# Embedding lookup, pairwise feature dot products and a three-layer MLP

A Trainium2 kernel in raw Bass, and a series of changes to it. Each change is traced through the code, then its result is given.

The 2048 samples run as four slabs of four 128-sample tiles; GpSimd gathers 19 features per sample by indirect DMA, and eight tables stay on chip as `hi` and `lo` parts from which one-hot matmuls pick rows. Tensor transposes the gathered rows, Scalar assembles `eT`, and Tensor forms each sample's 27 by 27 dot products in the two `dots` banks, which Scalar copies into `z`. SP stores `z` to a DRAM scratch whose rows hold 40 columns, the first 13 repeated, and loads it back into `zT` with feature pairs on partitions. Tensor and Scalar run the three dense layers one slab behind, and the last slab is finished in three pieces, with Vector sharing the copies into `eT`. Semaphore counts order all engines and DMAs, with loop-dependent wait values in the steady slabs.

## The inputs

The reference program's inputs, by name, type and shape:

~~~text
dense_ctx: float32 [2048, 16]
ids: int32 [2048, 27]
tbl_0: float32 [12500, 128]
tbl_1: float32 [1250, 128]
tbl_2: float32 [1250, 128]
tbl_3: float32 [125000, 128]
tbl_4: float32 [1250, 128]
tbl_5: float32 [1000, 128]
tbl_6: float32 [12500, 128]
tbl_7: float32 [1250, 128]
tbl_8: float32 [1250, 128]
tbl_9: float32 [12500, 128]
tbl_10: float32 [1250, 128]
tbl_11: float32 [1000, 128]
tbl_12: float32 [12500, 128]
tbl_13: float32 [12500, 128]
tbl_14: float32 [1250, 128]
tbl_15: float32 [1000, 128]
tbl_16: float32 [12500, 128]
tbl_17: float32 [1000, 128]
tbl_18: float32 [1000, 128]
tbl_19: float32 [12500, 128]
tbl_20: float32 [1250, 128]
tbl_21: float32 [12500, 128]
tbl_22: float32 [1250, 128]
tbl_23: float32 [1250, 128]
tbl_24: float32 [1000, 128]
tbl_25: float32 [1000, 128]
tbl_26: float32 [1000, 128]
W_top1: float32 [367, 512]
b_top1: float32 [512]
W_top2: float32 [512, 256]
b_top2: float32 [256]
W_top3: float32 [256, 1]
~~~

## The kernel

This version passes the check below.

~~~python
import numpy as np
SAMPLES, DIM, FEATURES, DENSE = 2048, 128, 27, 16
TILE, TILES_PER_SLAB = 128, 4
SLAB = TILE * TILES_PER_SLAB
SLABS = SAMPLES // SLAB
GROUPS, GROUP = 4, 32
HALF = GROUP // 2
PICKED_ROWS = {5: 1000, 11: 1000, 15: 1000, 17: 1000, 18: 1000, 24: 1000, 25: 1000, 26: 1000}
PICKED = list(PICKED_ROWS)
GATHERED = [f for f in range(FEATURES) if f not in PICKED]
NP, NG = len(PICKED), len(GATHERED)
ORDER = GATHERED + PICKED
CHUNK = 125
CHUNKS = [PICKED_ROWS[f] // CHUNK for f in PICKED]
FIRST = [sum(CHUNKS[:k]) for k in range(NP)]
ALL = sum(CHUNKS)
SHIFTS = (FEATURES - 1) // 2
WRAPPED = FEATURES + SHIFTS
PARTS = 3
ANCHORS = FEATURES // PARTS
PAIRS = ANCHORS * SHIFTS
DENSE_IN = [8, 8, 0]
PART_ROWS = [PAIRS + d for d in DENSE_IN]
H1, H2 = 512, 256
H1C, H2C = H1 // 128, H2 // 128
PER_BANK = 4
BANKFULS = [GATHERED[a:a + PER_BANK] for a in range(0, NG, PER_BANK)]
NB = len(BANKFULS)
RING = 7
RAW = 2
RAW_SIZE = max(CHUNKS) * DIM
LAST_PIECES = [(0, 2), (2, 3), (3, 4)]
MLP = H1C + H2C + 1
TRIPS = [(s, 0, TILES_PER_SLAB) for s in range(SLABS - 1)] + [(SLABS - 1, a, b) for a, b in LAST_PIECES]
WHOLE = SLABS - 1
TURN, PICK, DOTS, LAYER = range(4)
def turn(tile, *banks):
    return [(TURN, tile, j) for j in banks]
def pick_of(*features):
    return [(PICK, 0, k) for k in features]
def dots_of(tile, *halves):
    return [(DOTS, tile, h) for h in halves]
def layer_of(*results, piece=None):
    return [(LAYER, piece, m) for m in results]
BANKS = range(NB)
BEFORE = -1
FIRST_STEPS = (turn(1, 0, 1) + dots_of(0, 0, 1) + turn(1, 2, 3, 4) + pick_of(0) + dots_of(1, 0, 1) + pick_of(1)
               + turn(2, *BANKS) + pick_of(2) + dots_of(2, 0) + pick_of(3) + dots_of(2, 1) + pick_of(4)
               + turn(3, *BANKS) + pick_of(5, 6) + dots_of(3, 0) + pick_of(7) + dots_of(3, 1))
STEPS = (turn(0, 0, 1) + pick_of(0) + turn(0, 2, 3, 4) + pick_of(1) + dots_of(0, 0, 1) + layer_of(0)
         + turn(1, 0, 1) + layer_of(1) + turn(1, 2, 3, 4) + pick_of(2) + dots_of(1, 0) + pick_of(3) + dots_of(1, 1)
         + turn(2, 0, 1) + layer_of(2) + turn(2, 2, 3, 4) + pick_of(4) + dots_of(2, 0) + layer_of(3) + pick_of(5)
         + dots_of(2, 1)
         + turn(3, 0, 1) + layer_of(4) + turn(3, 2, 3, 4) + pick_of(6) + dots_of(3, 0) + pick_of(7) + dots_of(3, 1)
         + layer_of(5, 6))
LAST_STEPS = (turn(0, *BANKS) + dots_of(0, 0, 1) + layer_of(0, 1)
              + turn(1, 0, 1) + layer_of(2) + turn(1, 2, 3, 4) + layer_of(3) + dots_of(1, 0) + layer_of(4)
              + dots_of(1, 1) + layer_of(5, 6)
              + turn(2, *BANKS) + dots_of(2, 0, 1) + layer_of(0, 1, 2, 3, 4, 5, piece=0)
              + turn(3, *BANKS) + layer_of(6, piece=0) + dots_of(3, 0, 1) + layer_of(*range(MLP), piece=1)
              + layer_of(*range(MLP), piece=2))
EARLY = 2
def first_layer_rows():
    rows = []
    dense = FEATURES * (FEATURES - 1) // 2
    for part in range(PARTS):
        for i in range(part * ANCHORS, (part + 1) * ANCHORS):
            for k in range(1, SHIFTS + 1):
                a, b = sorted((ORDER[i], ORDER[(i + k) % FEATURES]))
                rows.append(b * (b - 1) // 2 + a)
        rows += range(dense, dense + DENSE_IN[part])
        dense += DENSE_IN[part]
    return rows
def dense_by_trip(dense):
    tiles = dense.reshape(SLABS, TILES_PER_SLAB, GROUPS, GROUP, DENSE)
    return np.concatenate([tiles[s, a:b].transpose(3, 1, 0, 2).reshape(DENSE, -1) for s, a, b in TRIPS], axis=1)
def constants():
    ident = np.eye(128, dtype=np.float32)
    row_of = np.concatenate([n * np.arange(CHUNK)[:, None] + np.arange(n)[None, :] for n in CHUNKS], axis=1)
    spread = np.repeat(np.eye(NP, dtype=np.float32)[:, :, None], CHUNK, axis=2).reshape(NP, NP * CHUNK)
    return ident, row_of.astype(np.float32), np.ascontiguousarray(spread)
def build(nc, ids, picked_ids, tables, denseT, w1, b1, w2, b2, w3, ident_in, row_of_in, spread_in, out):
    from contextlib import ExitStack
    import concourse.bass as bass
    from concourse import mybir
    from concourse.alu_op_type import AluOpType as ALU
    F32, F16, F32R, I32, U32 = mybir.dt.float32, mybir.dt.float16, mybir.dt.float32r, mybir.dt.int32, mybir.dt.uint32
    ACT = mybir.ActivationFunctionType
    grams = nc.dram_tensor("grams", [FEATURES, WRAPPED, SLAB], F32, kind="Internal").ap()
    last_grams = [nc.dram_tensor(f"last_grams{i}", [FEATURES, WRAPPED, (b - a) * TILE], F32, kind="Internal").ap()
                  for i, (a, b) in enumerate(LAST_PIECES)]
    Q = SLAB // GROUPS
    ctx = ExitStack()
    with ctx:
        def sb(name, shape, dt=F32):
            return ctx.enter_context(nc.sbuf_tensor(name, shape, dt))
        def pb(name):
            return ctx.enter_context(nc.psum_tensor(name, [128, 512], F32))
        def sem(name):
            return ctx.enter_context(nc.semaphore(name))
        ident = sb("ident", [128, 128])
        row_of = sb("row_of", [CHUNK, ALL])
        spread = sb("spread", [NP, NP * CHUNK], F16)
        pids = sb("pids", [NP, SAMPLES], F16)
        index = sb("index", [128, TILES_PER_SLAB, FEATURES], I32)
        rows = sb("rows", [128, 2, NG, DIM])
        hi = sb("hi", [CHUNK, ALL * DIM], F32R)
        lo = sb("lo", [CHUNK, ALL * DIM], F32R)
        onehot = sb("onehot", [CHUNK, RING, SLAB], F32R)
        pickedT = sb("pickedT", [128, 2, NP, SLAB])
        eT = sb("eT", [128, TILE, FEATURES])
        z = sb("z", [128, FEATURES, Q])
        raw = z[:, :, :].rearrange("p j q -> p (j q)")
        zT = sb("zT", [max(PART_ROWS), PARTS, SLAB])
        w1s = sb("w1s", [max(PART_ROWS), PARTS, H1])
        w2s = sb("w2s", [128, H1C, H2])
        w3s = sb("w3s", [128, H2C])
        b1s = sb("b1s", [128, H1C])
        b2s = sb("b2s", [128, H2C])
        h1 = sb("h1", [128, H1C, SLAB])
        h2 = sb("h2", [128, H2C, SLAB])
        ys = sb("ys", [1, SLAB])
        spread_raw = zT[0:NP, :, :].rearrange("p a b -> p (a b)")[:, 0:NP * CHUNK]
        near = h2[0:CHUNK, :, :]
        pids_raw = h1[0:NP, :, :].rearrange("p a b -> p (a b)").bitcast(I32)
        turned = [pb(f"turned{k}") for k in range(2)]
        idb = [pb(f"idb{k}") for k in range(2)]
        pick = pb("pick")
        dots = [pb(f"dots{k}") for k in range(2)]
        layer = pb("layer")
        first_banks = [pick, layer]
        index_loaded = [sem(f"index_loaded{t}") for t in range(TILES_PER_SLAB)]
        gathered = [sem(f"gathered{k}") for k in range(2)]
        ident_loaded = sem("ident_loaded")
        small_loaded = sem("small_loaded")
        weights_loaded = sem("weights_loaded")
        raw_loaded = [sem(f"raw_loaded{k}") for k in range(RAW)]
        hi_split, lo_split = sem("hi_split"), sem("lo_split")
        ids_ready, ids_near, dots_cleared = sem("ids_ready"), sem("ids_near"), sem("dots_cleared")
        turned_filled, turned_copied = sem("turned_filled"), sem("turned_copied")
        vector_turned_copied = sem("vector_turned_copied")
        idb_filled = sem("idb_filled")
        onehot_ready, onehot_used = sem("onehot_ready"), sem("onehot_used")
        pick_copied, picked_placed = sem("pick_copied"), sem("picked_placed")
        dots_filled, dots_copied = sem("dots_filled"), sem("dots_copied")
        grams_stored, zT_loaded = sem("grams_stored"), sem("zT_loaded")
        layer_filled, layer_copied = sem("layer_filled"), sem("layer_copied")
        y_stored, table_in = sem("y_stored"), sem("table_in")
        waited = sem("waited")
        def raw_of(k):
            return raw[0:CHUNK, (k % RAW) * RAW_SIZE:(k % RAW) * RAW_SIZE + CHUNKS[k] * DIM]
        def table_of(k):
            return slice(FIRST[k] * DIM, (FIRST[k] + CHUNKS[k]) * DIM)
        def layer_place(trip, m):
            if not isinstance(trip, int) or trip < WHOLE:
                return layer, slice(0, SLAB)
            _, t0, t1 = TRIPS[trip]
            return [layer, pick, idb[0], idb[1]][(MLP * (trip - WHOLE) + m) % 4], slice(t0 * TILE, t1 * TILE)
        def shared(t, j):
            m = NB * t + j + 1
            return NB * TILES_PER_SLAB * WHOLE + (m + 1) // 2, m // 2
        def used_before(i):
            return i - RING if i >= RING else max(j for j in range(ALL) if j % RING == i) - ALL
        GRAM_STORES, ZT_LOADS = 2 * GROUPS, PARTS + 2
        block = ctx.enter_context(nc.Block())
        @block.gpsimd
        def _(pool):
            def slab(s, first):
                for t in range(TILES_PER_SLAB):
                    n = s * TILES_PER_SLAB + t
                    pool.wait_ge(index_loaded[t], 16 * (s + 1))
                    if not (first and t < 2):
                        pool.wait_ge(turned_filled, NB * (n - 1))
                    pool.sem_inc(waited, 1)
                    for a, f in enumerate(GATHERED):
                        pool.indirect_dma_start(
                            rows[:, t % 2, a, :], None, tables[f],
                            bass.IndirectOffsetOnAxis(ap=index[:, t, f:f + 1].bitcast(U32), axis=0),
                        ).then_inc(gathered[t % 2], 16)
            slab(0, True)
            with pool.Fori(1, SLABS) as s:
                slab(s, False)
        @block.sync
        def _(sp):
            by_tile = ids.rearrange("(n p) f -> p n f", p=TILE)
            tables_by_row = [tables[f].rearrange("(p c) d -> p (c d)", c=c) for f, c in zip(PICKED, CHUNKS)]
            for t in range(TILES_PER_SLAB):
                sp.dma_start(index[:, t, :], by_tile[:, t, :]).then_inc(index_loaded[t], 16)
                if t < RAW:
                    sp.dma_start(raw_of(t), tables_by_row[t]).then_inc(raw_loaded[t], 16)
            for k in range(RAW, NP):
                sp.wait_ge(hi_split, k - RAW + 1)
                sp.wait_ge(lo_split, k - RAW + 1)
                sp.dma_start(raw_of(k), tables_by_row[k]).then_inc(raw_loaded[k % RAW], 16)
            at = 0
            for part, r in enumerate(PART_ROWS):
                sp.dma_start(w1s[0:r, part, :], w1[at:at + r, :]).then_inc(weights_loaded, 16)
                at += r
            sp.dma_start(w2s[:, :, :], w2.rearrange("(c p) n -> p c n", p=128)).then_inc(weights_loaded, 16)
            sp.dma_start(w3s[:, :], w3).then_inc(weights_loaded, 16)
            sp.dma_start(b1s[:, :], b1).then_inc(weights_loaded, 16)
            sp.dma_start(b2s[:, :], b2).then_inc(weights_loaded, 16)
            def next_indices(s):
                for t in range(TILES_PER_SLAB):
                    sp.wait_ge(gathered[t % 2], 16 * NG * (2 * s + t // 2 + 1))
                    sp.sem_inc(waited, 1)
                    sp.dma_start(index[:, t, :], by_tile[:, bass.ds((s + 1) * TILES_PER_SLAB + t, 1), :]
                                 .rearrange("p n f -> p (n f)")).then_inc(index_loaded[t], 16)
            def pairs_to_partitions(trip, first):
                whole = not isinstance(trip, int) or trip < WHOLE
                s, t0, t1 = (trip, 0, TILES_PER_SLAB) if whole else TRIPS[trip]
                sp.wait_ge(dots_copied, 2 * (TILES_PER_SLAB * s + t1))
                sp.sem_inc(waited, 1)
                if not first:
                    sp.wait_ge(zT_loaded, 16 * ZT_LOADS * trip)
                to = grams if whole else last_grams[trip - WHOLE]
                n = (t1 - t0) * TILE
                each = n // GROUPS
                for g in range(GROUPS):
                    for at, width in ((0, FEATURES), (FEATURES, SHIFTS)):
                        sp.dma_start(to[:, at:at + width, g * each:(g + 1) * each],
                                     z[g * 32:g * 32 + FEATURES, 0:width, t0 * GROUP:t1 * GROUP])\
                          .then_inc(grams_stored, 16)
                if not first:
                    sp.wait_ge(layer_filled, MLP * ((trip if whole else WHOLE) - 1) + H1C)
                    sp.sem_inc(waited, 1)
                at = 0
                cols = slice(t0 * TILE, t1 * TILE)
                for part, d in enumerate(DENSE_IN):
                    if d:
                        sp.dma_start(zT[PAIRS:PAIRS + d, part, cols], denseT[at:at + d, bass.ds(s * SLAB + t0 * TILE, n)])\
                          .then_inc(zT_loaded, 16)
                        at += d
                sp.wait_ge(grams_stored, 16 * GRAM_STORES * (trip + 1))
                for part in range(PARTS):
                    i = part * ANCHORS
                    src = bass.AP(to.tensor, (i * WRAPPED + i + 1) * n, [[(WRAPPED + 1) * n, ANCHORS], [n, SHIFTS], [1, n]])
                    sp.dma_start(zT[0:PAIRS, part, cols], src).then_inc(zT_loaded, 16)
            def store_y(trip):
                whole = not isinstance(trip, int) or trip < WHOLE
                s, t0, t1 = (trip, 0, TILES_PER_SLAB) if whole else TRIPS[trip]
                sp.wait_ge(layer_copied, MLP * (trip + 1))
                sp.sem_inc(waited, 1)
                dst = out[bass.ds(s * SLAB + t0 * TILE, (t1 - t0) * TILE), :]
                sp.dma_start(dst.rearrange("(t g q) o -> o g t q", g=GROUPS, q=GROUP),
                             ys[:, t0 * TILE:t1 * TILE].rearrange("o (g t q) -> o g t q", g=GROUPS, q=GROUP))\
                  .then_inc(y_stored, 16)
            next_indices(0)
            pairs_to_partitions(0, True)
            with sp.Fori(1, SLABS - 1) as s:
                next_indices(s)
                pairs_to_partitions(s, False)
                store_y(s - 1)
            pairs_to_partitions(WHOLE, False)
            store_y(WHOLE - 1)
            for trip in range(WHOLE + 1, len(TRIPS)):
                pairs_to_partitions(trip, False)
                store_y(trip - 1)
            store_y(len(TRIPS) - 1)
            sp.wait_ge(y_stored, 16 * len(TRIPS))
        @block.scalar
        def _(act):
            for dst, src in ((row_of[:, :], row_of_in), (spread_raw, spread_in), (pids_raw, picked_ids)):
                act.dma_start(dst, src).then_inc(small_loaded, 16)
            act.dma_start(ident[:, :], ident_in).then_inc(ident_loaded, 16)
            act.wait_ge(dots_cleared, 1)
            nc.scalar.copy(ys[:, 0:1], dots[0][0:1, 0:1]).then_inc(table_in, 1)
            def copy_turned(s, t, j, first):
                n = s * TILES_PER_SLAB + t
                if j < 2 and not (first and t == 0):
                    act.wait_ge(dots_filled, 2 * n)
                act.wait_ge(turned_filled, NB * n + j + 1)
                a, fs = j * PER_BANK, len(BANKFULS[j])
                nc.scalar.copy(eT[:, :, a:a + fs].rearrange("p b f -> p f b"),
                               turned[(NB * t + j) % 2][:, 0:fs * TILE].rearrange("p (f b) -> p f b", f=fs))\
                  .then_inc(turned_copied, 1)
            def place_picked(s, t):
                act.wait_ge(pick_copied, NP * (s + 1))
                nc.scalar.copy(eT[:, :, NG:FEATURES].rearrange("p b f -> p f b"),
                               pickedT[:, bass.ds(s % 2, 1), :, t * TILE:(t + 1) * TILE]
                               .rearrange("p o f b -> p (o f) b")).then_inc(picked_placed, 1)
            def copy_pick(s, k, bank):
                act.wait_ge(onehot_used, ALL * s + FIRST[k] + CHUNKS[k])
                nc.scalar.copy(pickedT[:, bass.ds(s % 2, 1), k, :].rearrange("p o b -> p (o b)"), bank[:, :])\
                  .then_inc(pick_copied, 1)
            def copy_layer(trip, m):
                act.wait_ge(layer_filled, MLP * trip + m + 1)
                bank, cols = layer_place(trip, m)
                src = bank[:, 0:cols.stop - cols.start]
                if m < H1C:
                    op = nc.scalar.activation(h1[:, m, cols], src, ACT.Relu, bias=b1s[:, m:m + 1])
                elif m < H1C + H2C:
                    op = nc.scalar.activation(h2[:, m - H1C, cols], src, ACT.Relu, bias=b2s[:, m - H1C:m - H1C + 1])
                else:
                    if not isinstance(trip, int) or trip > 0:
                        act.wait_ge(y_stored, 16 * (trip if not isinstance(trip, int) or trip < WHOLE else WHOLE))
                    op = nc.scalar.copy(ys[:, cols], src[0:1, :])
                op.then_inc(layer_copied, 1)
            def copy_dots(s, t, h, first):
                if t == 0 and h == 0 and not first:
                    act.wait_ge(grams_stored, 16 * GRAM_STORES * s)
                act.wait_ge(dots_filled, 2 * (s * TILES_PER_SLAB + t) + h + 1)
                q = t % TILES_PER_SLAB * GROUP + h * HALF
                nc.scalar.copy(z[:, :, q:q + HALF].rearrange("p j q -> p q j"),
                               dots[h][:, 0:HALF * FEATURES].rearrange("p (q j) -> p q j", q=HALF))\
                  .then_inc(dots_copied, 1)
            def slab(s, steps, first, last=False):
                for kind, at, x in steps:
                    if kind == TURN and last:
                        if (NB * at + x) % 2 == 0:
                            copy_turned(s, at, x, first)
                    elif kind == TURN:
                        copy_turned(s, at, x, first)
                        if x == 0:
                            place_picked(s, at)
                    elif kind == PICK:
                        copy_pick(s + 1, x, pick)
                    elif kind == DOTS:
                        copy_dots(s, at, x, first)
                    elif at is None:
                        copy_layer(s - 1, x)
                    else:
                        copy_layer(WHOLE + at, x)
            def copy_ids(k):
                act.wait_ge(idb_filled, k + 1)
                if k >= 2:
                    act.wait_ge(onehot_ready, FIRST[k - 1])
                nc.scalar.copy(near[:, k % 2, :], idb[k % 2][0:CHUNK, :]).then_inc(ids_near, 1)
            def split_high(k):
                act.wait_ge(raw_loaded[k % RAW], 16 * (k // RAW + 1))
                nc.scalar.copy(hi[:, table_of(k)], raw_of(k)).then_inc(hi_split, 1)
            split_high(0)
            copy_ids(0)
            split_high(1)
            copy_ids(1)
            for k in range(NP):
                copy_pick(0, k, first_banks[k % 2])
                if k == EARLY:
                    for j in BANKS:
                        copy_turned(0, 0, j, True)
                if k + 2 < NP:
                    copy_ids(k + 2)
                    split_high(k + 2)
            place_picked(0, 0)
            act.wait_ge(weights_loaded, 16 * (PARTS + 4))
            slab(0, FIRST_STEPS, True)
            with act.Fori(1, SLABS - 1) as s:
                slab(s, STEPS, False)
            slab(SLABS - 1, LAST_STEPS, False, last=True)
        @block.vector
        def _(dve):
            for d in dots:
                nc.vector.memset(d[:, :], 0.0).then_inc(dots_cleared, 1)
            dve.wait_ge(small_loaded, 48)
            nc.vector.tensor_copy(spread[:, :], spread_raw).then_inc(ids_ready, 1)
            nc.vector.tensor_copy(pids[:, :], pids_raw).then_inc(ids_ready, 1)
            def one_hots(s, k, first):
                if first:
                    dve.wait_ge(ids_near, k + 1)
                    spread_out = near[:, k % 2, :]
                else:
                    dve.wait_ge(idb_filled, NP * s + k + 1)
                    spread_out = idb[k % 2][0:CHUNK, :]
                for i in range(FIRST[k], FIRST[k] + CHUNKS[k]):
                    if not (first and i < RING):
                        dve.wait_ge(onehot_used, ALL * s + used_before(i) + 1)
                    nc.vector.tensor_scalar(onehot[:, i % RING, :], spread_out, row_of[:, i:i + 1], None,
                                            ALU.is_equal).then_inc(onehot_ready, 1)
            for k in range(NP):
                dve.wait_ge(hi_split, k + 1)
                nc.vector.tensor_tensor(lo[:, table_of(k)], raw_of(k), hi[:, table_of(k)].bitcast(F32),
                                        ALU.subtract).then_inc(lo_split, 1)
                one_hots(0, k, True)
            with dve.Fori(1, SLABS) as s:
                for k in range(NP):
                    one_hots(s, k, False)
            for t in range(TILES_PER_SLAB):
                dve.wait_ge(dots_filled, 2 * (TILES_PER_SLAB * WHOLE + t))
                if t == 0:
                    dve.wait_ge(pick_copied, NP * SLABS)
                nc.vector.tensor_copy(eT[:, :, NG:FEATURES].rearrange("p b f -> p f b"),
                                      pickedT[:, WHOLE % 2, :, t * TILE:(t + 1) * TILE]).then_inc(picked_placed, 1)
                for j in BANKS:
                    if (NB * t + j) % 2 == 1:
                        dve.wait_ge(turned_filled, NB * (TILES_PER_SLAB * WHOLE + t) + j + 1)
                        a, fs = j * PER_BANK, len(BANKFULS[j])
                        nc.vector.tensor_copy(eT[:, :, a:a + fs].rearrange("p b f -> p f b"),
                                              turned[1][:, 0:fs * TILE].rearrange("p (f b) -> p f b", f=fs))\
                          .then_inc(vector_turned_copied, 1)
        @block.tensor
        def _(pe):
            def turn_rows(s, t, j, first, last=False):
                n = s * TILES_PER_SLAB + t
                if j == 0:
                    pe.wait_ge(gathered[t % 2], 16 * NG * (2 * s + t // 2 + 1))
                if last and NB * t + j >= 2:
                    by_scalar, by_vector = shared(t, j - 2)
                    if (NB * t + j) % 2 == 0:
                        pe.wait_ge(turned_copied, by_scalar)
                    else:
                        pe.wait_ge(vector_turned_copied, by_vector)
                elif not (first and t == 0 and j < 2):
                    pe.wait_ge(turned_copied, NB * n + j - 1)
                for c in range(len(BANKFULS[j])):
                    op = nc.tensor.transpose(turned[(NB * t + j) % 2][:, c * TILE:(c + 1) * TILE],
                                             rows[:, t % 2, j * PER_BANK + c, :], ident[:, :])
                op.then_inc(turned_filled, 1)
            def spread_ids(s, k, first):
                if not (first and k < 2):
                    pe.wait_ge(onehot_ready, ALL * s + (FIRST[k - 1] if k >= 2 else 0))
                    pe.sem_inc(waited, 1)
                nc.tensor.matmul(idb[k % 2][0:CHUNK, :], spread[:, k * CHUNK:(k + 1) * CHUNK],
                                 pids[:, bass.ds(s * SLAB, SLAB)], start=True, stop=True).then_inc(idb_filled, 1)
            def pick_feature(s, k, bank, first):
                if k + 1 < NP:
                    spread_ids(s, k + 1, first)
                if not first or k >= 2:
                    pe.wait_ge(pick_copied, k - 1 if first else NP * s + k)
                if first:
                    pe.wait_ge(lo_split, k + 1)
                for c in range(CHUNKS[k]):
                    i = FIRST[k] + c
                    pe.wait_ge(onehot_ready, ALL * s + i + 1)
                    part = slice(i * DIM, (i + 1) * DIM)
                    nc.tensor.matmul(bank[:, :], hi[:, part], onehot[:, i % RING, :], start=c == 0, stop=False)
                    nc.tensor.matmul(bank[:, :], lo[:, part], onehot[:, i % RING, :], start=False,
                                     stop=c == CHUNKS[k] - 1).then_inc(onehot_used, 1)
            def dot_products(s, t, h, first, last=False):
                n = s * TILES_PER_SLAB + t
                if h == 0:
                    if last:
                        by_scalar, by_vector = shared(t, NB - 1)
                        pe.wait_ge(turned_copied, by_scalar)
                        pe.wait_ge(vector_turned_copied, by_vector)
                    else:
                        pe.wait_ge(turned_copied, NB * (n + 1))
                    pe.wait_ge(picked_placed, n + 1)
                if first and t == 0:
                    pe.wait_ge(dots_cleared, h + 1)
                else:
                    pe.wait_ge(dots_copied, 2 * n + h - 1)
                for q in range(HALF):
                    for g in range(GROUPS):
                        b = g * GROUP + h * HALF + q
                        op = nc.tensor.matmul(dots[h][g * 32:g * 32 + FEATURES, q * FEATURES:(q + 1) * FEATURES],
                                              eT[:, b, :], eT[:, b, :], start=True, stop=True, tile_position=(0, 32 * g))
                op.then_inc(dots_filled, 1)
            def dense_layer(trip, m):
                if m == 0:
                    pe.wait_ge(zT_loaded, 16 * ZT_LOADS * (trip + 1))
                bank, cols = layer_place(trip, m)
                if not isinstance(trip, int) or trip < WHOLE:
                    if not (isinstance(trip, int) and trip == 0 and m == 0):
                        pe.wait_ge(layer_copied, MLP * trip + m)
                else:
                    bank_free = max(MLP * trip + m - 3, MLP * WHOLE)
                    layer_read = MLP * trip + (0 if m < H1C else H1C if m < H1C + H2C else H1C + H2C)
                    pe.wait_ge(layer_copied, max(bank_free, layer_read))
                if m < H1C:
                    terms = [(w1s[0:r, p, m * 128:(m + 1) * 128], zT[0:r, p, cols]) for p, r in enumerate(PART_ROWS)]
                elif m < H1C + H2C:
                    a = (m - H1C) * 128
                    terms = [(w2s[:, c, a:a + 128], h1[:, c, cols]) for c in range(H1C)]
                else:
                    terms = [(w3s[:, c:c + 1], h2[:, c, cols]) for c in range(H2C)]
                to = bank[0:128 if m < MLP - 1 else 1, 0:cols.stop - cols.start]
                for i, (w, x) in enumerate(terms):
                    op = nc.tensor.matmul(to, w, x, start=i == 0, stop=i == len(terms) - 1)
                op.then_inc(layer_filled, 1)
            def slab(s, steps, first, last=False):
                if any(kind == PICK for kind, _, _ in steps):
                    spread_ids(s + 1, 0, False)
                for kind, at, x in steps:
                    if kind == TURN:
                        turn_rows(s, at, x, first, last)
                    elif kind == PICK:
                        pick_feature(s + 1, x, pick, False)
                    elif kind == DOTS:
                        dot_products(s, at, x, first, last)
                    elif at is None:
                        dense_layer(s - 1, x)
                    else:
                        dense_layer(WHOLE + at, x)
            pe.wait_ge(ids_ready, 2)
            spread_ids(0, 0, True)
            for k in range(NP):
                pick_feature(0, k, first_banks[k % 2], True)
                if k == EARLY:
                    pe.wait_ge(ident_loaded, 16)
                    for j in BANKS:
                        turn_rows(0, 0, j, True)
            pe.wait_ge(weights_loaded, 16 * (PARTS + 4))
            slab(0, FIRST_STEPS, True)
            with pe.Fori(1, SLABS - 1) as s:
                slab(s, STEPS, False)
            pe.wait_ge(pick_copied, NP * SLABS)
            slab(SLABS - 1, LAST_STEPS, False, last=True)
def kernel(**inputs):
    import concourse.bacc as bacc
    from concourse import mybir
    from concourse.bass_utils import run_bass_kernel_spmd
    nc = bacc.Bacc("TRN2", target_bir_lowering=False, num_devices=1)
    ids = np.ascontiguousarray(inputs["ids"])
    w1 = np.asarray(inputs["W_top1"])
    ident, row_of, spread = constants()
    arrays = {
        "ids": ids,
        "picked_ids": np.ascontiguousarray(ids.T[PICKED]),
        "denseT": dense_by_trip(np.asarray(inputs["dense_ctx"])),
        "w1": np.ascontiguousarray(w1[first_layer_rows()]),
        "b1": np.ascontiguousarray(np.asarray(inputs["b_top1"]).reshape(H1C, 128).T),
        "w2": np.ascontiguousarray(inputs["W_top2"]),
        "b2": np.ascontiguousarray(np.asarray(inputs["b_top2"]).reshape(H2C, 128).T),
        "w3": np.ascontiguousarray(np.asarray(inputs["W_top3"]).reshape(H2C, 128).T),
        "ident_in": ident, "row_of_in": row_of, "spread_in": spread,
    }
    arrays |= {f"tbl_{f}": np.ascontiguousarray(inputs[f"tbl_{f}"]) for f in range(FEATURES)}
    aps = {n: nc.dram_tensor(f"in_{n}", a.shape, mybir.dt.from_np(a.dtype), kind="ExternalInput").ap()
           for n, a in arrays.items()}
    tables = [aps.pop(f"tbl_{f}") for f in range(FEATURES)]
    out = nc.dram_tensor("out_y", [SAMPLES, 1], mybir.dt.float32, kind="ExternalOutput").ap()
    build(nc, tables=tables, out=out, **aps)
    result = run_bass_kernel_spmd(nc, [{f"in_{n}": a for n, a in arrays.items()}], core_ids=[0])
    return result.results[0]["out_y"]
~~~

## The check

Each version is built for the chip and then run in the instruction-level simulator with its race detector on. The run must end, and the outputs must be finite and agree with the reference within bounds. A version can fail by a data race (a PSUM bank conflict among them), a semaphore race, a deadlock, NaN or inf, wrong values, a read of memory that it has not written, or a refusal by the build. The simulator fills memory that was never written with NaN and refuses most reads of bytes that still belong to an earlier tile.

## Change 1, to the kernel above

This one passes the check and is taken as given; a later change starts from it.

~~~diff
--- before.py
+++ after.py
@@ -156,6 +156,10 @@
                 return layer, slice(0, SLAB)
             _, t0, t1 = TRIPS[trip]
             return [layer, pick, idb[0], idb[1]][(MLP * (trip - WHOLE) + m) % 4], slice(t0 * TILE, t1 * TILE)
+        def to_z(bank, t, h, columns, at):
+            q = t * GROUP + h * HALF
+            return (z[:, at:at + columns, q:q + HALF].rearrange("p j q -> p q j"),
+                    bank[:, 0:HALF * FEATURES].rearrange("p (q j) -> p q j", q=HALF)[:, :, 0:columns])
         def shared(t, j):
             m = NB * t + j + 1
             return NB * TILES_PER_SLAB * WHOLE + (m + 1) // 2, m // 2
~~~

## Change 2, on top of change 1

~~~diff
--- before.py
+++ after.py
@@ -109,7 +109,7 @@
         onehot = sb("onehot", [CHUNK, RING, SLAB], F32R)
         pickedT = sb("pickedT", [128, 2, NP, SLAB])
         eT = sb("eT", [128, TILE, FEATURES])
-        z = sb("z", [128, FEATURES, Q])
+        z = sb("z", [128, WRAPPED, Q])
         raw = z[:, :, :].rearrange("p j q -> p (j q)")
         zT = sb("zT", [max(PART_ROWS), PARTS, SLAB])
         w1s = sb("w1s", [max(PART_ROWS), PARTS, H1])
@@ -142,7 +142,7 @@
         idb_filled = sem("idb_filled")
         onehot_ready, onehot_used = sem("onehot_ready"), sem("onehot_used")
         pick_copied, picked_placed = sem("pick_copied"), sem("picked_placed")
-        dots_filled, dots_copied = sem("dots_filled"), sem("dots_copied")
+        dots_filled, dots_copied, dots_wrapped = sem("dots_filled"), sem("dots_copied"), sem("dots_wrapped")
         grams_stored, zT_loaded = sem("grams_stored"), sem("zT_loaded")
         layer_filled, layer_copied = sem("layer_filled"), sem("layer_copied")
         y_stored, table_in = sem("y_stored"), sem("table_in")
@@ -165,7 +165,7 @@
             return NB * TILES_PER_SLAB * WHOLE + (m + 1) // 2, m // 2
         def used_before(i):
             return i - RING if i >= RING else max(j for j in range(ALL) if j % RING == i) - ALL
-        GRAM_STORES, ZT_LOADS = 2 * GROUPS, PARTS + 2
+        GRAM_STORES, ZT_LOADS = GROUPS, PARTS + 2
         block = ctx.enter_context(nc.Block())
         @block.gpsimd
         def _(pool):
@@ -214,6 +214,7 @@
                 whole = not isinstance(trip, int) or trip < WHOLE
                 s, t0, t1 = (trip, 0, TILES_PER_SLAB) if whole else TRIPS[trip]
                 sp.wait_ge(dots_copied, 2 * (TILES_PER_SLAB * s + t1))
+                sp.wait_ge(dots_wrapped, 2 * (TILES_PER_SLAB * s + t1))
                 sp.sem_inc(waited, 1)
                 if not first:
                     sp.wait_ge(zT_loaded, 16 * ZT_LOADS * trip)
@@ -221,10 +222,8 @@
                 n = (t1 - t0) * TILE
                 each = n // GROUPS
                 for g in range(GROUPS):
-                    for at, width in ((0, FEATURES), (FEATURES, SHIFTS)):
-                        sp.dma_start(to[:, at:at + width, g * each:(g + 1) * each],
-                                     z[g * 32:g * 32 + FEATURES, 0:width, t0 * GROUP:t1 * GROUP])\
-                          .then_inc(grams_stored, 16)
+                    sp.dma_start(to[:, :, g * each:(g + 1) * each], z[g * 32:g * 32 + FEATURES, :, t0 * GROUP:t1 * GROUP])\
+                      .then_inc(grams_stored, 16)
                 if not first:
                     sp.wait_ge(layer_filled, MLP * ((trip if whole else WHOLE) - 1) + H1C)
                     sp.sem_inc(waited, 1)
@@ -300,14 +299,13 @@
                         act.wait_ge(y_stored, 16 * (trip if not isinstance(trip, int) or trip < WHOLE else WHOLE))
                     op = nc.scalar.copy(ys[:, cols], src[0:1, :])
                 op.then_inc(layer_copied, 1)
-            def copy_dots(s, t, h, first):
+            def copy_dots(s, t, h, first, last):
                 if t == 0 and h == 0 and not first:
                     act.wait_ge(grams_stored, 16 * GRAM_STORES * s)
                 act.wait_ge(dots_filled, 2 * (s * TILES_PER_SLAB + t) + h + 1)
-                q = t % TILES_PER_SLAB * GROUP + h * HALF
-                nc.scalar.copy(z[:, :, q:q + HALF].rearrange("p j q -> p q j"),
-                               dots[h][:, 0:HALF * FEATURES].rearrange("p (q j) -> p q j", q=HALF))\
-                  .then_inc(dots_copied, 1)
+                nc.scalar.copy(*to_z(dots[h], t, h, FEATURES, 0)).then_inc(dots_copied, 1)
+                if not last:
+                    nc.scalar.copy(*to_z(dots[h], t, h, SHIFTS, FEATURES)).then_inc(dots_wrapped, 1)
             def slab(s, steps, first, last=False):
                 for kind, at, x in steps:
                     if kind == TURN and last:
@@ -320,7 +318,7 @@
                     elif kind == PICK:
                         copy_pick(s + 1, x, pick)
                     elif kind == DOTS:
-                        copy_dots(s, at, x, first)
+                        copy_dots(s, at, x, first, last)
                     elif at is None:
                         copy_layer(s - 1, x)
                     else:
@@ -391,6 +389,11 @@
                         nc.vector.tensor_copy(eT[:, :, a:a + fs].rearrange("p b f -> p f b"),
                                               turned[1][:, 0:fs * TILE].rearrange("p (f b) -> p f b", f=fs))\
                           .then_inc(vector_turned_copied, 1)
+                if t == 0:
+                    dve.wait_ge(grams_stored, 16 * GRAM_STORES * WHOLE)
+                for h in range(2):
+                    dve.wait_ge(dots_filled, 2 * (TILES_PER_SLAB * WHOLE + t) + h + 1)
+                    nc.vector.tensor_copy(*to_z(dots[h], t, h, SHIFTS, FEATURES)).then_inc(dots_wrapped, 1)
         @block.tensor
         def _(pe):
             def turn_rows(s, t, j, first, last=False):
@@ -443,6 +446,7 @@
                     pe.wait_ge(dots_cleared, h + 1)
                 else:
                     pe.wait_ge(dots_copied, 2 * n + h - 1)
+                    pe.wait_ge(dots_wrapped, 2 * n + h - 1)
                 for q in range(HALF):
                     for g in range(GROUPS):
                         b = g * GROUP + h * HALF + q
~~~

`z` grows to `WRAPPED` columns, a second copy from `dots[h]` fills the added ones, on Vector in the last slab, and each group is stored once. Two things are to be checked: whether Scalar and Vector reads of one `dots[h]` bank in the last slab are kept from colliding, and whether each awaited `dots_wrapped` count covers the intended copies although two engines raise it.

In the last slab, `WHOLE` is 3. For `t = 0`, `h = 0`, `copy_dots` on Scalar waits for `grams_stored` at 192 and `dots_filled` at 25, then reads `dots[0]`. Vector's new loop waits for the same 192 and the same 25, then reads `dots[0]` through `to_z`. The counts these two copies raise, `dots_copied` and `dots_wrapped`, are awaited by Tensor and SP, so they order the refill and the stores, while the two readers are released together. Both reads span partitions 0 to 127 of one bank. The Trainium skill's PSUM page states that two engines on one bank and quadrant collide, reads against reads included, with no arbitration.

The counts themselves hold. Scalar raises `dots_wrapped` eight times in each of slabs 0 to 2, which makes 24. Vector's first raise follows `grams_stored` at 192, which needs trip 2's stores, and SP issued those after `dots_wrapped` reached 24. Vector therefore supplies 25 to 32 in order.

The version breaks at the unordered pair of reads of `dots[0]`, on the last slab's first half-tile.

Verdict: it fails with a data race.

Result: the version failed with a data race.

~~~text
PsumBankConflict: PSUM bank conflict (core 0): Activation READ(dots0) and the earlier DVE READ(dots0) both use PSUM bank 5, partitions 0-31, and nothing orders them: the earlier instruction is DVE instruction #272 and engine Activation is only synchronized with DVE instructions through #271. Two engines may not access one 2048-byte PSUM bank within the same 32-partition quadrant at the same time, reads included and whether or not their bytes overlap (here partitions 0-127 on DVE and 0-127 on Activation): the bank is one single-ported RAM per partition and the hardware does not arbitrate. On trn2 the NEFF runs to completion and NRT reports TRAINIUM_NC_ERROR_TYPE_PSUM_COLLISION (NRT_EXEC_COMPLETED_WITH_ERR, code 1004), a colliding read can return corrupted data and a colliding Activation or DVE write is mostly dropped; measured for every pairing of a PE write, an Activation read or write and a DVE read or write in one block, clean across quadrants and across banks. Order the two with a semaphore wait, or put them on different banks. (neuron-cc's scheduler fences such pairs, in a pass concourse does not run; Tile serializes the accesses to each PSUM bank.)
[cut]
~~~

## Change 3, to the kernel above

~~~diff
--- before.py
+++ after.py
@@ -109,7 +109,7 @@
         onehot = sb("onehot", [CHUNK, RING, SLAB], F32R)
         pickedT = sb("pickedT", [128, 2, NP, SLAB])
         eT = sb("eT", [128, TILE, FEATURES])
-        z = sb("z", [128, FEATURES, Q])
+        z = sb("z", [128, WRAPPED, Q])
         raw = z[:, :, :].rearrange("p j q -> p (j q)")
         zT = sb("zT", [max(PART_ROWS), PARTS, SLAB])
         w1s = sb("w1s", [max(PART_ROWS), PARTS, H1])
@@ -142,7 +142,7 @@
         idb_filled = sem("idb_filled")
         onehot_ready, onehot_used = sem("onehot_ready"), sem("onehot_used")
         pick_copied, picked_placed = sem("pick_copied"), sem("picked_placed")
-        dots_filled, dots_copied = sem("dots_filled"), sem("dots_copied")
+        dots_filled, dots_copied, dots_wrapped = sem("dots_filled"), sem("dots_copied"), sem("dots_wrapped")
         grams_stored, zT_loaded = sem("grams_stored"), sem("zT_loaded")
         layer_filled, layer_copied = sem("layer_filled"), sem("layer_copied")
         y_stored, table_in = sem("y_stored"), sem("table_in")
@@ -156,12 +156,15 @@
                 return layer, slice(0, SLAB)
             _, t0, t1 = TRIPS[trip]
             return [layer, pick, idb[0], idb[1]][(MLP * (trip - WHOLE) + m) % 4], slice(t0 * TILE, t1 * TILE)
+        def repeated(t, h):
+            q = t * GROUP + h * HALF
+            return z[:, FEATURES:WRAPPED, q:q + HALF], z[:, 0:SHIFTS, q:q + HALF]
         def shared(t, j):
             m = NB * t + j + 1
             return NB * TILES_PER_SLAB * WHOLE + (m + 1) // 2, m // 2
         def used_before(i):
             return i - RING if i >= RING else max(j for j in range(ALL) if j % RING == i) - ALL
-        GRAM_STORES, ZT_LOADS = 2 * GROUPS, PARTS + 2
+        GRAM_STORES, ZT_LOADS = GROUPS, PARTS + 2
         block = ctx.enter_context(nc.Block())
         @block.gpsimd
         def _(pool):
@@ -210,6 +213,7 @@
                 whole = not isinstance(trip, int) or trip < WHOLE
                 s, t0, t1 = (trip, 0, TILES_PER_SLAB) if whole else TRIPS[trip]
                 sp.wait_ge(dots_copied, 2 * (TILES_PER_SLAB * s + t1))
+                sp.wait_ge(dots_wrapped, 2 * (TILES_PER_SLAB * s + t1))
                 sp.sem_inc(waited, 1)
                 if not first:
                     sp.wait_ge(zT_loaded, 16 * ZT_LOADS * trip)
@@ -217,10 +221,8 @@
                 n = (t1 - t0) * TILE
                 each = n // GROUPS
                 for g in range(GROUPS):
-                    for at, width in ((0, FEATURES), (FEATURES, SHIFTS)):
-                        sp.dma_start(to[:, at:at + width, g * each:(g + 1) * each],
-                                     z[g * 32:g * 32 + FEATURES, 0:width, t0 * GROUP:t1 * GROUP])\
-                          .then_inc(grams_stored, 16)
+                    sp.dma_start(to[:, :, g * each:(g + 1) * each], z[g * 32:g * 32 + FEATURES, :, t0 * GROUP:t1 * GROUP])\
+                      .then_inc(grams_stored, 16)
                 if not first:
                     sp.wait_ge(layer_filled, MLP * ((trip if whole else WHOLE) - 1) + H1C)
                     sp.sem_inc(waited, 1)
@@ -296,14 +298,17 @@
                         act.wait_ge(y_stored, 16 * (trip if not isinstance(trip, int) or trip < WHOLE else WHOLE))
                     op = nc.scalar.copy(ys[:, cols], src[0:1, :])
                 op.then_inc(layer_copied, 1)
-            def copy_dots(s, t, h, first):
+            def copy_dots(s, t, h, first, last):
                 if t == 0 and h == 0 and not first:
                     act.wait_ge(grams_stored, 16 * GRAM_STORES * s)
                 act.wait_ge(dots_filled, 2 * (s * TILES_PER_SLAB + t) + h + 1)
                 q = t % TILES_PER_SLAB * GROUP + h * HALF
-                nc.scalar.copy(z[:, :, q:q + HALF].rearrange("p j q -> p q j"),
+                nc.scalar.copy(z[:, 0:FEATURES, q:q + HALF].rearrange("p j q -> p q j"),
                                dots[h][:, 0:HALF * FEATURES].rearrange("p (q j) -> p q j", q=HALF))\
                   .then_inc(dots_copied, 1)
+                if not last:
+                    act.wait_ge(dots_copied, 2 * (s * TILES_PER_SLAB + t) + h + 1)
+                    nc.scalar.copy(*repeated(t, h)).then_inc(dots_wrapped, 1)
             def slab(s, steps, first, last=False):
                 for kind, at, x in steps:
                     if kind == TURN and last:
@@ -316,7 +321,7 @@
                     elif kind == PICK:
                         copy_pick(s + 1, x, pick)
                     elif kind == DOTS:
-                        copy_dots(s, at, x, first)
+                        copy_dots(s, at, x, first, last)
                     elif at is None:
                         copy_layer(s - 1, x)
                     else:
@@ -387,6 +392,9 @@
                         nc.vector.tensor_copy(eT[:, :, a:a + fs].rearrange("p b f -> p f b"),
                                               turned[1][:, 0:fs * TILE].rearrange("p (f b) -> p f b", f=fs))\
                           .then_inc(vector_turned_copied, 1)
+                for h in range(2):
+                    dve.wait_ge(dots_copied, 2 * (TILES_PER_SLAB * WHOLE + t) + h + 1)
+                    nc.vector.tensor_copy(*repeated(t, h)).then_inc(dots_wrapped, 1)
         @block.tensor
         def _(pe):
             def turn_rows(s, t, j, first, last=False):
@@ -439,6 +447,7 @@
                     pe.wait_ge(dots_cleared, h + 1)
                 else:
                     pe.wait_ge(dots_copied, 2 * n + h - 1)
+                    pe.wait_ge(dots_wrapped, 2 * n + h - 1)
                 for q in range(HALF):
                     for g in range(GROUPS):
                         b = g * GROUP + h * HALF + q
~~~

`z` grows to `WRAPPED` columns, a copy within `z` repeats its first `SHIFTS` columns, on Vector in the last slab, and each group is stored once. Two things are to be checked: whether every `repeated` copy reads `z` only after the Scalar copy has landed, and whether Vector's writes to `z` in the last slab follow the previous slab's stores.

Only `copy_dots` raises `dots_copied`, once per tile and half, in order. Its increment for slab `s`, tile `t`, half `h` is number `2 * (s * TILES_PER_SLAB + t) + h + 1`, which is what Scalar awaits before its `repeated` copy. Vector awaits the same formula in the last slab, 25 to 32. The increment sits on the copying instruction, and the Trainium skill's PSUM page says such updates fire on completion, so `z[:, 0:SHIFTS]` has landed before either engine reads it.

Each trip now issues four stores of 16, so trips 0 to 2 add 192 to `grams_stored`. Scalar's first copy of the last slab waits for `16 * GRAM_STORES * s`, also 192, and trip 3's stores cannot contribute because they wait for `dots_copied` at 28. Vector's first write needs count 25, raised by that very copy, so it follows the earlier stores.

SP's store waits ask `dots_wrapped` for 8, 16, 24, 28, 30 and 32. Scalar supplies 24, all needed before trip 2's stores, and Vector the remaining eight.

Verdict: it passes the check.

Result: the version passed the check.

## Change 4, to the kernel above

~~~diff
--- before.py
+++ after.py
@@ -161,7 +161,7 @@
             return NB * TILES_PER_SLAB * WHOLE + (m + 1) // 2, m // 2
         def used_before(i):
             return i - RING if i >= RING else max(j for j in range(ALL) if j % RING == i) - ALL
-        GRAM_STORES, ZT_LOADS = 2 * GROUPS, PARTS + 2
+        GRAM_STORES, ZT_LOADS = GROUPS, PARTS + 2
         block = ctx.enter_context(nc.Block())
         @block.gpsimd
         def _(pool):
~~~

The constant `GRAM_STORES` becomes `GROUPS` instead of `2 * GROUPS`, and the loop that issues the stores stays as it is. Two things are to be checked: whether the `grams_stored` wait before the `zT` loads is met only once all of the trip's stores have landed, and whether the `grams_stored` wait in `copy_dots` is met only once those stores have read `z`.

A trip's loop issues eight stores, four groups times the widths `FEATURES` and `SHIFTS`, each adding 16 to `grams_stored`, 128 in all. With `GRAM_STORES` at 4, SP's wait before the `zT` loads of trip 0 asks for 64 while all eight may be in flight. The Trainium skill's DMA page states that completion is not in issue order and that transfers sharing a semaphore fill each other's count, so any mix of the eight can make 64. The `zT` loads read all 512 samples of each row they touch, including groups 2 and 3, and anchor 26 reads columns 27 to 39, which only the `SHIFTS`-wide stores write. Those bytes of `grams` can still be unwritten when the wait passes.

In `copy_dots`, slab 1 also waits for 64, against the 128 that trip 0 produces, so Scalar can overwrite `z` while stores still read it. That is a second fault. SP's wait is the earlier one in the code's flow: it belongs to trip 0, behind those stores with only the dense loads between, and the other belongs to slab 1.

Verdict: it fails with a semaphore race.

Result: the version failed with a semaphore race.

~~~text
SemaphoreRace: SP (I-615) waits for semaphore $126 grams_stored >= 64, which can be met by SP (I-604) (incremented it to 16), SP (I-605) (incremented it to 32), SP (I-606) (incremented it to 48), SP (I-607) (incremented it to 64) and also by SP (I-608) (incremented it to 80), SP (I-609) (incremented it to 96), SP (I-610) (incremented it to 112), SP (I-611) (incremented it to 128): on hardware the wait may pass after either.
~~~

## Change 5, on top of change 3

~~~diff
--- before.py
+++ after.py
@@ -447,7 +447,6 @@
                     pe.wait_ge(dots_cleared, h + 1)
                 else:
                     pe.wait_ge(dots_copied, 2 * n + h - 1)
-                    pe.wait_ge(dots_wrapped, 2 * n + h - 1)
                 for q in range(HALF):
                     for g in range(GROUPS):
                         b = g * GROUP + h * HALF + q
~~~

The Tensor engine's wait on `dots_wrapped` in `dot_products` is removed, and its wait on `dots_copied` stays. Two things are to be checked: whether `dots_copied` alone covers every read of `dots[h]` that must precede its refill, and whether the `dots_wrapped` count awaited in `pairs_to_partitions` still covers every `repeated` copy of the trip, with Scalar and Vector both raising it.

Apart from Scalar's start-up copy from `dots[0]` into `ys`, which precedes the `picked_placed` raise that the first tile awaits, the reads of `dots[h]` are Scalar's copies in `copy_dots`, in every slab. Both slices that `repeated(t, h)` returns lie in `z`, so neither Scalar's nor Vector's use of it touches the bank. Tensor refills half `h` for tile `n` after `dots_copied` reaches `2 * n + h - 1`. The copy of half `h` of tile `n - 1` is increment `2 * (n - 1) + h + 1`, the same number; for `n = 13`, `h = 0` it is 25. The very first tile waits on `dots_cleared`. Every bank read therefore precedes its refill.

SP still waits for `dots_wrapped` at 8, 16, 24, 28, 30 and 32. Scalar raises it 24 times. Vector's first raise needs `dots_copied` at 25, from a copy that waited for `grams_stored` at 192, and trip 2's stores in that figure waited for `dots_wrapped` at 24. Vector's eight raises thus come as 25 to 32, in tile order.

Tensor may now run ahead of `repeated`, but `q` gives each half-tile its own 16 places on the last axis of `z`, reused only after the slab's stores.

Verdict: it passes the check.

Result: the version passed the check.

## Change 6, on top of change 5

~~~diff
--- before.py
+++ after.py
@@ -307,7 +307,6 @@
                                dots[h][:, 0:HALF * FEATURES].rearrange("p (q j) -> p q j", q=HALF))\
                   .then_inc(dots_copied, 1)
                 if not last:
-                    act.wait_ge(dots_copied, 2 * (s * TILES_PER_SLAB + t) + h + 1)
                     nc.scalar.copy(*repeated(t, h)).then_inc(dots_wrapped, 1)
             def slab(s, steps, first, last=False):
                 for kind, at, x in steps:
~~~

Scalar's own wait on `dots_copied` between its copy from `dots[h]` into `z` and its `repeated` copy is removed. Two things are to be checked: whether the `repeated` copy's read of `z[:, 0:SHIFTS]` is ordered after the preceding Scalar write has landed, and whether the waits in `pairs_to_partitions` on `dots_copied` and `dots_wrapped` still cover all that its stores read.

In slab 0, tile 0, half 0, Scalar's first copy writes `z[:, 0:27, 0:16]` and raises `dots_copied`. The next Scalar instruction, `repeated(0, 0)`, reads `z[:, 0:13, 0:16]` and now stands directly behind it. The first copy runs with `q` outermost, so `q = 15` falls in its last 27 of 432 elements, while the second reads `q = 15` of column 0 as its sixteenth element. Scalar's queue is in order, but order of issue does not make a write visible. The Trainium skill's VectorE page reports a ScalarE result read stale by that engine's next instruction, and says that AWS's compiler treats a same-engine read after write as needing a semaphore. The read is thus unordered against the write.

In `pairs_to_partitions`, trip 0 still waits for 8 on `dots_copied` and 8 on `dots_wrapped`, which cover all the copies its stores read. Those counts show that the copies ended, and say nothing of what the repeated columns took in.

At this first half-tile `z` can still hold raw table values, so columns 27 to 39 can receive those in place of dot products.

Verdict: it fails with a data race.

Result: the version failed with a data race.

~~~text
RaceCondition: Single-core race (core 0)
READ(z) without proper synchronization with prior op WRITE(z) which is Activation instruction #39, but this READ is only synchronized with Activation instructions through #35.
Prior Instruction I-864 : ACT TensorCopy wait:S[dots_filled]>=1 out=[dt.float32@z_set:[[5120, 128], [1, 16], [128, 27]]] in=[dt.float32@dots0_set:[[512, 128], [1, 432]]]  update:S[dots_copied]++1
Current Instruction I-865 : ACT TensorCopy out=[dt.float32@z_set+3456:[[5120, 128], [128, 13], [1, 16]]] in=[dt.float32@z_set:[[5120, 128], [128, 13], [1, 16]]]  update:S[dots_wrapped]++1
  Fi
~~~
